# A change to a kernel

A Trainium2 kernel in Tile for eight cores. Each change is traced through the code before it is run; then its result is given, and at the end why.

## The reference

~~~python
import numpy as np
import jax
import jax.numpy as jnp
def _softmax(x, axis=-1):
    return jax.nn.softmax(x, axis=axis)
def _gelu(x):
    return jax.nn.gelu(x, approximate=True)
def _silu(x):
    return jax.nn.silu(x)
def _sigmoid(x):
    return jax.nn.sigmoid(x)
def _layernorm(x, axis=-1, eps=1e-05):
    m = jnp.mean(x, axis=axis, keepdims=True)
    v = jnp.var(x, axis=axis, keepdims=True)
    return (x - m) / jnp.sqrt(v + eps)
def _scatter_add(tgt, idx, src, axis=0):
    return tgt.at[idx].add(src)
def _segment_sum(src, seg, n):
    return jax.ops.segment_sum(src, seg, n)
kernel_name = 'mk_macaron_d1_jaxref_r8_df00b2'
def setup_float32(seed: int=0):
    np.random.seed(seed)
    _w = jnp.asarray
    def _L0_attn_setup():
        import jax, jax.numpy as jnp
        import numpy as np
        D_MODEL = 128
        key = jax.random.key(0)
        k1, k2, k3, k4 = jax.random.split(key, 4)
        B, T, D, E = (8, 256, 128, 128)
        x = jax.random.normal(k1, (B, T, D), dtype=jnp.float32)
        Wq = jax.random.normal(k2, (D, E), dtype=jnp.float32) * (1.0 / np.sqrt(D))
        Wk = jax.random.normal(k3, (D, E), dtype=jnp.float32) * (1.0 / np.sqrt(D))
        Wv = jax.random.normal(k4, (D, E), dtype=jnp.float32) * (1.0 / np.sqrt(D))
        return {'x': x, 'Wq': Wq, 'Wk': Wk, 'Wv': Wv}
    _L0_attn_in = _L0_attn_setup()
    def _L0_ffn_setup():
        import jax, jax.numpy as jnp
        import numpy as np
        B, S, H, NH, E, F = (4, 128, 128, 16, 8, 512)
        D = H // NH
        EPS = 1e-05
        def _layernorm(x, g, b):
            mu = jnp.mean(x, axis=-1, keepdims=True)
            var = jnp.var(x, axis=-1, keepdims=True)
            return (x - mu) * jax.lax.rsqrt(var + EPS) * g + b
        key = jax.random.key(0)
        ks = jax.random.split(key, 16)
        s = 0.02
        return {'x': jax.random.normal(ks[0], (B, S, H), jnp.float32), 'ln1_g': jnp.ones((H,), jnp.float32), 'ln1_b': jnp.zeros((H,), jnp.float32), 'ln2_g': jnp.ones((H,), jnp.float32), 'ln2_b': jnp.zeros((H,), jnp.float32), 'wq': jax.random.normal(ks[1], (H, H), jnp.float32) * s, 'bq': jnp.zeros((H,), jnp.float32), 'wk': jax.random.normal(ks[2], (H, H), jnp.float32) * s, 'bk': jnp.zeros((H,), jnp.float32), 'wv': jax.random.normal(ks[3], (H, H), jnp.float32) * s, 'bv': jnp.zeros((H,), jnp.float32), 'wo': jax.random.normal(ks[4], (H, H), jnp.float32) * s, 'bo': jnp.zeros((H,), jnp.float32), 'gate_w': jax.random.normal(ks[5], (H, E), jnp.float32) * s, 'gate_b': jnp.zeros((E,), jnp.float32), 'w1': jax.random.normal(ks[6], (E, H, F), jnp.float32) * s, 'b1': jnp.zeros((E, F), jnp.float32), 'w2': jax.random.normal(ks[7], (E, F, H), jnp.float32) * s, 'b2': jnp.zeros((E, H), jnp.float32)}
    _L0_ffn_in = _L0_ffn_setup()
    _d = {'L0_attn_x': _L0_attn_in['x'], 'L0_attn_Wq': _L0_attn_in['Wq'], 'L0_attn_Wk': _L0_attn_in['Wk'], 'L0_attn_Wv': _L0_attn_in['Wv'], 'L0_ffn_ln1_g': _L0_ffn_in['ln1_g'], 'L0_ffn_ln1_b': _L0_ffn_in['ln1_b'], 'L0_ffn_ln2_g': _L0_ffn_in['ln2_g'], 'L0_ffn_ln2_b': _L0_ffn_in['ln2_b'], 'L0_ffn_wq': _L0_ffn_in['wq'], 'L0_ffn_bq': _L0_ffn_in['bq'], 'L0_ffn_wk': _L0_ffn_in['wk'], 'L0_ffn_bk': _L0_ffn_in['bk'], 'L0_ffn_wv': _L0_ffn_in['wv'], 'L0_ffn_bv': _L0_ffn_in['bv'], 'L0_ffn_wo': _L0_ffn_in['wo'], 'L0_ffn_bo': _L0_ffn_in['bo'], 'L0_ffn_gate_w': _L0_ffn_in['gate_w'], 'L0_ffn_gate_b': _L0_ffn_in['gate_b'], 'L0_ffn_w1': _L0_ffn_in['w1'], 'L0_ffn_b1': _L0_ffn_in['b1'], 'L0_ffn_w2': _L0_ffn_in['w2'], 'L0_ffn_b2': _L0_ffn_in['b2']}
    _x0 = _d['L0_attn_x']
    _d['L0_attn_x'] = jax.random.normal(jax.random.fold_in(jax.random.key(0), 1), (4, 512, 128), dtype=_x0.dtype)
    del _x0
    return _d
def reference_float32(L0_attn_x, L0_attn_Wq, L0_attn_Wk, L0_attn_Wv, L0_ffn_ln1_g, L0_ffn_ln1_b, L0_ffn_ln2_g, L0_ffn_ln2_b, L0_ffn_wq, L0_ffn_bq, L0_ffn_wk, L0_ffn_bk, L0_ffn_wv, L0_ffn_bv, L0_ffn_wo, L0_ffn_bo, L0_ffn_gate_w, L0_ffn_gate_b, L0_ffn_w1, L0_ffn_b1, L0_ffn_w2, L0_ffn_b2):
    def _L0_attn_ref(x, Wq, Wk, Wv):
        import jax, jax.numpy as jnp
        import numpy as np
        D_MODEL = 128
        T = x.shape[1]
        Q = x @ Wq
        K = x @ Wk
        V = x @ Wv
        scale = 1.0 / jnp.sqrt(jnp.asarray(D_MODEL, dtype=x.dtype))
        w = jnp.einsum('bte,bse->bts', Q, K) * scale
        causal = jnp.tril(jnp.ones((T, T), dtype=bool))
        w = jnp.where(causal, w, -jnp.inf)
        w = jax.nn.softmax(w, axis=-1)
        return w @ V
    def _L0_ffn_ref(x, ln1_g, ln1_b, ln2_g, ln2_b, wq, bq, wk, bk, wv, bv, wo, bo, gate_w, gate_b, w1, b1, w2, b2):
        import jax, jax.numpy as jnp
        import numpy as np
        B, S, H, NH, E, F = (4, 128, 128, 16, 8, 512)
        D = H // NH
        EPS = 1e-05
        def _layernorm(x, g, b):
            mu = jnp.mean(x, axis=-1, keepdims=True)
            var = jnp.var(x, axis=-1, keepdims=True)
            return (x - mu) * jax.lax.rsqrt(var + EPS) * g + b
        b, s, h = x.shape
        hn = _layernorm(x, ln1_g, ln1_b)
        q = (hn @ wq + bq).reshape(b, s, NH, D).transpose(0, 2, 1, 3)
        k = (hn @ wk + bk).reshape(b, s, NH, D).transpose(0, 2, 1, 3)
        v = (hn @ wv + bv).reshape(b, s, NH, D).transpose(0, 2, 1, 3)
        scores = jnp.einsum('bhqd,bhkd->bhqk', q, k) / jnp.sqrt(jnp.float32(D))
        attn = jax.nn.softmax(scores, axis=-1)
        o = jnp.einsum('bhqk,bhkd->bhqd', attn, v)
        o = o.transpose(0, 2, 1, 3).reshape(b, s, h)
        x = x + (o @ wo + bo)
        hn2 = _layernorm(x, ln2_g, ln2_b).reshape(-1, h)
        logits = hn2 @ gate_w + gate_b
        idx = jnp.argmax(logits, axis=-1)
        mid = jax.nn.relu(jnp.einsum('th,ehf->etf', hn2, w1) + b1[:, None, :])
        y = jnp.einsum('etf,efh->eth', mid, w2) + b2[:, None, :]
        moe = y[idx, jnp.arange(hn2.shape[0])]
        return x + moe.reshape(b, s, h)
    x = L0_attn_x
    x = x + 0.5 * _L0_ffn_ref(_layernorm(x, axis=-1), L0_ffn_ln1_g, L0_ffn_ln1_b, L0_ffn_ln2_g, L0_ffn_ln2_b, L0_ffn_wq, L0_ffn_bq, L0_ffn_wk, L0_ffn_bk, L0_ffn_wv, L0_ffn_bv, L0_ffn_wo, L0_ffn_bo, L0_ffn_gate_w, L0_ffn_gate_b, L0_ffn_w1, L0_ffn_b1, L0_ffn_w2, L0_ffn_b2)
    x = x + _L0_attn_ref(_layernorm(x, axis=-1), L0_attn_Wq, L0_attn_Wk, L0_attn_Wv)
    x = x + 0.5 * _L0_ffn_ref(_layernorm(x, axis=-1), L0_ffn_ln1_g, L0_ffn_ln1_b, L0_ffn_ln2_g, L0_ffn_ln2_b, L0_ffn_wq, L0_ffn_bq, L0_ffn_wk, L0_ffn_bk, L0_ffn_wv, L0_ffn_bv, L0_ffn_wo, L0_ffn_bo, L0_ffn_gate_w, L0_ffn_gate_b, L0_ffn_w1, L0_ffn_b1, L0_ffn_w2, L0_ffn_b2)
    return x
_drawn_inputs = setup_float32
def setup_float32(seed=0):
    import zlib
    import numpy as np
    out = dict(_drawn_inputs(seed))
    spreads = {'L0_ffn_ln1_g': (1.0, 0.6),
     'L0_ffn_ln1_b': (0.0, 0.8),
     'L0_ffn_ln2_g': (1.0, 0.2),
     'L0_ffn_ln2_b': (0.0, 0.403),
     'L0_ffn_bq': (0.0, 0.8),
     'L0_ffn_bk': (0.0, 0.8),
     'L0_ffn_bv': (0.0, 0.442),
     'L0_ffn_bo': (0.0, 0.1),
     'L0_ffn_gate_b': (0.0, 0.1),
     'L0_ffn_b1': (0.0, 0.45),
     'L0_ffn_b2': (0.0, 0.1)}
    factors = {'L0_ffn_wq': 8.0, 'L0_ffn_wk': 8.0, 'L0_ffn_wv': 7.476, 'L0_ffn_wo': 3.194}
    for name, (base, spread) in spreads.items():
        noise = np.random.default_rng([zlib.crc32(name.encode()), seed]).standard_normal(out[name].shape)
        drawn = base * np.exp(spread * noise) if base else spread * noise
        out[name] = jnp.asarray(drawn.astype(out[name].dtype))
    for name, factor in factors.items():
        out[name] = (out[name] * factor).astype(out[name].dtype)
    return out
def setup_inputs():
    return {k: jnp.asarray(v).astype(jnp.bfloat16) for k, v in setup_float32(0).items()}
def reference(**inputs):
    out = reference_float32(**{k: v.astype(jnp.float32) for k, v in inputs.items()})
    return jax.tree.map(lambda v: v.astype(jnp.bfloat16), out)
~~~

## The kernel

This version passes the check below.

~~~python
import math
import concourse.bass as bass
from concourse import mybir
from concourse.libnrt import (
    TRN2_NUM_CORES_PER_NODE as NODE,
    PhysicalAddress,
    get_dma_mask_from_physical,
    logical_to_physical_core_id,
)
from concourse.kernels.custom_comms.operand import DstId, remote_transfer
F32 = mybir.dt.float32
F16 = mybir.dt.float16
BF = mybir.dt.bfloat16
I32 = mybir.dt.int32
U32 = mybir.dt.uint32
A = mybir.ActivationFunctionType
O = mybir.AluOpType
X = mybir.AxisListType.X
EPS = 1e-5
SH = 0.25
NEG = -30000.0
C1 = 35.0
RMAX, RMIN = 1e30, 1e-30
TINY = 1e-37
ISQ8 = 1.0 / math.sqrt(8.0)
ISQ128 = 1.0 / math.sqrt(128.0)
NE = 8
def input_shard_spec():
    return {}
def _arms(tc, engines):
    for arm in tc.SwitchCoreId(engines, n=2 * NODE):
        yield arm, arm.logical % 8
def _send(cc, arm, rank, sem, src, dst, n_eng):
    base = arm.logical - arm.logical % 8
    pd = logical_to_physical_core_id(base + rank, arm.node_id_4, trn_type="TRN2")
    m = get_dma_mask_from_physical(arm.pa.phys, pd)
    es = [e for e in range(16) if m >> e & 1][:n_eng]
    assert len(es) == n_eng
    pa = PhysicalAddress.from_phys(pd)
    cc.remote_dma_fused(
        [
            remote_transfer(
                dst_ids=[DstId(rid=pa.rid, pnc=pa.pnc)],
                dma_engine_mask=sum(1 << e for e in es),
                remote_sem=sem.sem,
                src=src,
                dst=dst,
            )
        ]
    )
QC = [0, 2]
PH = [[0, 1], [2, 3]]
class Kern:
    def __init__(self, tc, ins, out, cp, wp, ps_s, ps_m, ps_v):
        self.tc, self.nc, self.ins, self.out = tc, tc.nc, ins, out
        self.cp, self.wp, self.ps_s, self.ps_m, self.ps_v = cp, wp, ps_s, ps_m, ps_v
    def mps(self, shape, dt=F32):
        return self.ps_m.tile(shape, dt, tag="m", name="m")
    def load(self):
        nc, tc, cp, ins = self.nc, self.tc, self.cp, self.ins
        p = lambda n: ins["L0_ffn_" + n]
        w = {n: cp.tile([128, 128], BF, name=n) for n in ("wk", "wq", "wv", "wo", "Wq", "Wk", "Wv")}
        self.w = w
        self.vb = cp.tile([128, 8], BF, name="vb")
        self.gw = cp.tile([128, 8], BF, name="gw")
        self.row = cp.tile([1, 128 + 8], BF, name="row")
        o = 0
        self.b1b = [cp.tile([128, 2048], BF, name=f"b1b{i}") for i in range(2)]
        self.b2n = cp.tile([8, 128], BF, name="b2n")
        self.bor, o = self.row[:, o : o + 128], o + 128
        self.gbr = self.row[:, o : o + 8]
        self.w1 = [cp.tile([128, 4, 512], BF, name=f"w1{i}") for i in range(2)]
        self.w2 = cp.tile([128, 8, 4, 128], BF, name="w2")
        one = lambda ap: ap.rearrange("(o n) -> o n", o=1)
        col = lambda eng, i, n: eng.dma_start(out=self.vb[:, i : i + 1], in_=p(n)[:].rearrange("(p o) -> p o", o=1))
        self.xb = [cp.tile([128, 128], BF, name=f"xb{i}") for i in range(4)]
        xd = ins["L0_attn_x"]
        S, C, G = nc.sync, nc.scalar, nc.gpsimd
        col(C, 0, "ln1_g")
        col(C, 1, "ln1_b")
        col(C, 4, "bq")
        nc.scalar.preload_act_table_set("natural_log_exp_and_others")
        for arm, r in _arms(tc, [mybir.EngineType.SP]):
            h = r & 1
            for i, b in enumerate((h, 1 - h, 2 + h, 3 - h)):
                S.dma_start(out=self.xb[i][:], in_=xd[r // 2, b * 128 : b * 128 + 128, :])
        for n in ("wq", "wk", "wv"):
            S.dma_start(out=w[n][:], in_=p(n)[:, :])
        col(S, 2, "ln2_g")
        col(S, 3, "ln2_b")
        for i in range(2):
            S.dma_start(out=self.w1[i][:], in_=p("w1")[4 * i : 4 * i + 4, :, :].rearrange("e h f -> h e f"))
            S.dma_start(out=self.b1b[i][:], in_=one(p("b1")[4 * i : 4 * i + 4, :].flatten()).to_broadcast([128, 2048]))
        S.dma_start(out=w["wo"][:], in_=p("wo")[:, :])
        col(S, 5, "bv")
        S.dma_start(out=self.bor, in_=one(p("bo")[:]))
        S.dma_start(out=self.gw[:], in_=p("gate_w")[:, :])
        S.dma_start(out=self.gbr, in_=one(p("gate_b")[:]))
        S.dma_start(out=self.w2[:], in_=p("w2")[:, :, :].rearrange("e (p c) h -> p e c h", c=4))
        S.dma_start(out=self.b2n[:], in_=p("b2")[:, :])
        for n in ("Wq", "Wk", "Wv"):
            S.dma_start(out=w[n][:], in_=ins["L0_attn_" + n][:, :])
    def consts(self):
        nc, tc, cp = self.nc, self.tc, self.cp
        G, V = nc.gpsimd, nc.vector
        self.warm = cp.tile([128, 512], F16, name="warm")
        V.memset(self.warm[:], 0.0)
        self.eps = cp.tile([128, 2], F32, name="epst")
        V.memset(self.eps[:, 0:1], EPS)
        V.memset(self.eps[:, 1:2], EPS * EPS)
        self.mc1 = cp.tile([128, 1], F32, name="mc1")
        V.memset(self.mc1[:], -C1)
        self.mh2 = cp.tile([128, 4], F32, name="mh2")
        V.memset(self.mh2[:], -0.5)
        self.one1 = cp.tile([1, 128], F16, name="one1")
        V.memset(self.one1[:], 1.0)
        self.onesh = cp.tile([1, 128], F16, name="onesh")
        V.memset(self.onesh[:], 1.0 / (128.0 * SH))
        self.R = cp.tile([128, 68], F32, name="R")
        V.memset(self.R[:], 1.0)
        self.vaug = [[cp.tile([128, 8, 2, 9], F16, name=f"vaug{f}{c}") for c in range(4)] for f in range(2)]
        self.vaug2 = [cp.tile([128, 129], F16, name=f"vaug2{c}") for c in range(4)]
        for c in range(4):
            V.memset(self.vaug[0][c][:], 1.0)
        self.ident = cp.tile([128, 128], F16, name="ident")
        G.memset(self.ident[:], 1.0)
        G.affine_select(out=self.ident[:], in_=self.ident[:], compare_op=O.is_equal, fill=0.0, base=0, pattern=[[-1, 128]], channel_multiplier=1)
        mk = cp.tile([128, 4, 4], F32, name="mk")
        G.memset(mk[:], ISQ8)
        G.affine_select(out=mk[:], in_=mk[:], compare_op=O.is_ge, fill=0.0, base=0, pattern=[[-8, 4], [-32, 4]], channel_multiplier=1)
        G.affine_select(out=mk[:], in_=mk[:], compare_op=O.is_ge, fill=0.0, base=7, pattern=[[8, 4], [32, 4]], channel_multiplier=-1)
        self.mj = cp.tile([128, 4], F32, name="mj")
        self.vec = cp.tile([128, 6], F32, name="vec")
        self.g1, self.b1, self.g2, self.b2, self.bq, self.bv = (self.vec[:, i : i + 1] for i in range(6))
        V.tensor_reduce(self.mj[:], mk[:], axis=X, op=O.add)
    def consts1(self):
        G = self.nc.gpsimd
        G.tensor_copy(self.vec[:, 0:2], self.vb[:, 0:2])
        G.tensor_copy(self.vec[:, 4:5], self.vb[:, 4:5])
    def consts2(self):
        nc, tc, cp = self.nc, self.tc, self.cp
        G, V = nc.gpsimd, nc.vector
        G.tensor_copy(self.vec[:, 2:4], self.vb[:, 2:4])
        self.identb = cp.tile([128, 128], BF, name="identb")
        G.tensor_copy(self.identb[:], self.ident[:])
        self.iot = cp.tile([128, 8], F32, name="iot")
        G.iota(self.iot[:], pattern=[[1, 8]], base=0, channel_multiplier=0, allow_small_or_imprecise_dtypes=True)
        self.mask0 = cp.tile([128, 2, 2, 128], F16, name="mask0")
        G.memset(self.mask0[:], 0.0)
        for i in range(2):
            G.affine_select(out=self.mask0[:, i, i, :], in_=self.mask0[:, i, i, :], compare_op=O.is_ge, fill=NEG, base=0, pattern=[[1, 128]], channel_multiplier=-1)
        for arm, r in _arms(tc, [mybir.EngineType.Pool]):
            h = r & 1
            G.memset(self.mask0[:, 0, 1, :], NEG if h else 0.0)
            G.memset(self.mask0[:, 1, 0, :], 0.0 if h else NEG)
        for c in range(4):
            G.memset(self.vaug2[c][:], 1.0)
            G.memset(self.vaug[1][c][:], 1.0)
    def warm_up(self, k):
        for i in range(k):
            n = 2 if i == k - 1 else 1
            self.nc.tensor.matmul(self.V[:, 0:n, :], lhsT=self.warm[:, 0:128], rhs=self.warm[:, 0 : n * 160], start=True, stop=True, skip_group_check=True)
    def prep_attn2(self):
        nc, cp = self.nc, self.cp
        t = self.mps([128, 2, 128], BF)
        nc.tensor.transpose(t[:, 0, :], self.w["Wq"][:], self.identb[:])
        nc.tensor.transpose(t[:, 1, :], self.w["Wk"][:], self.identb[:])
        wt = cp.tile([128, 2, 128], BF, name="wqkT")
        nc.vector.tensor_copy(wt[:], t[:])
        a = self.mps([128, 128])
        nc.tensor.matmul(a[:], lhsT=wt[:, 0, :], rhs=wt[:, 1, :], start=True, stop=True)
        self.A2 = cp.tile([128, 128], F16, name="A2")
        nc.vector.tensor_scalar(self.A2[:], a[:], ISQ128, None, op0=O.mult)
    def prep_out(self):
        nc, cp = self.nc, self.cp
        b = self.mps([1, 128])
        nc.tensor.matmul(b[:], lhsT=self.vb[:, 5:6], rhs=self.w["wo"][:], start=True, stop=False)
        nc.tensor.matmul(b[:], lhsT=self.one1[:, 0:1], rhs=self.bor, start=False, stop=True)
        self.bo2 = cp.tile([1, 128], F16, name="bo2")
        nc.vector.tensor_copy(self.bo2[:], b[:])
    def prep_moe(self):
        nc, cp = self.nc, self.cp
        d = cp.tile([128, 1], F32, name="dcol")
        nc.gpsimd.tensor_scalar(d[:], self.b2, 1.0 / SH, None, op0=O.mult)
        nc.gpsimd.tensor_tensor(d[:], d[:], self.g2, op=O.subtract)
        nc.gpsimd.tensor_scalar(d[:], d[:], 1.0 / 128.0, None, op0=O.mult)
        D = cp.tile([128, 128], F16, name="Dm")
        nc.gpsimd.tensor_scalar(D[:], self.ident[:], self.g2, d[:], op0=O.mult, op1=O.add)
        self.W1 = [cp.tile([128, 512], F16, name=f"W1s{e}") for e in range(8)]
        self.GW = cp.tile([128, 8], F16, name="GWs")
        for e in range(8):
            c = self.mps([128, 512])
            nc.tensor.matmul(c[:], lhsT=D[:], rhs=self.w1[e // 4][:, e % 4, :], start=True, stop=True)
            nc.vector.scalar_tensor_tensor(self.W1[e][:], self.b1b[e // 4][:, e % 4 * 512 : e % 4 * 512 + 512], 1.0 / (128.0 * SH), c[:], op0=O.mult, op1=O.add)
            yield
        g = self.mps([128, 8])
        nc.tensor.matmul(g[:], lhsT=D[:], rhs=self.gw[:], start=True, stop=False)
        nc.tensor.matmul(g[:], lhsT=self.onesh[:], rhs=self.gbr, start=False, stop=True)
        nc.vector.tensor_copy(self.GW[:], g[:])
        self.prep_attn2()
        self.prep_out()
        yield
    def stats(self, mv, src, n=128):
        nc = self.nc
        st = self.wp.tile([128, 6], F32, tag="st", name="st", bufs=6)
        nc.vector.bn_stats(st[0:n], src)
        nc.vector.bn_aggr(mv, st[0:n])
    def rstd(self, out, var, n=128, k=1, double=False, act=True):
        nc = self.nc
        l = self.wp.tile([128, 4], F32, tag="ln", name="ln", bufs=8)[0:n, 0:k]
        if act:
            bias = self.eps[0:n, 1:2] if double else self.eps[0:n, 0:1]
            nc.scalar.activation(l, var, A.Ln, scale=1.0 + EPS if double else 1.0, bias=bias)
            nc.scalar.activation(out, l, A.Exp, scale=-0.5)
        else:
            if double:
                nc.vector.tensor_scalar(l, var, 1.0 + EPS, EPS * EPS, op0=O.mult, op1=O.add)
            else:
                nc.vector.tensor_scalar(l, var, EPS, None, op0=O.add)
            nc.gpsimd.tensor_tensor(out, l, self.mh2[0:n, 0:k], op=O.pow)
    def new_ffn(self, f, xs, qc, tag=""):
        cp = self.cp
        s = type("S", (), {})()
        s.f, s.xs, s.qc = f, xs, qc
        s.kT = [cp.tile([128, 128], F16, name=f"kT{tag}{f}{c}") for c in range(4)]
        s.Q = [cp.tile([128, 4, 128], F16, name=f"Q{tag}{f}{t}") for t in range(len(qc))]
        s.h0 = [cp.tile([128, 128], F32, name=f"h0{tag}{f}{t}") for t in range(len(qc))]
        s.tag = tag
        s.started = [False] * 2
        s.st = {}
        return s
    def front_stats(self, s, cs, act):
        k = len(cs)
        mv = self.cp.tile([128, k, 2], F32, name=f"mvf{s.tag}{s.f}{cs[0]}")
        r = self.cp.tile([128, k], F32, name=f"rf{s.tag}{s.f}{cs[0]}")
        r0 = self.cp.tile([128, k], F32, name=f"r0f{s.tag}{s.f}{cs[0]}")
        for i, c in enumerate(cs):
            self.stats(mv[:, i, :], s.xs[c])
            s.st[c] = (mv[:, i, 0:1], r[:, i : i + 1], r0[:, i : i + 1])
        self.rstd(r[:], mv[:, :, 1], k=k, double=True, act=act)
        self.rstd(r0[:], mv[:, :, 1], k=k, act=act)
    def front(self, s, c, act):
        nc, wp = self.nc, self.wp
        x = s.xs[c]
        mu, r1, r0 = s.st[c]
        xn = wp.tile([128, 128], F16, tag="xnf", name="xnf", bufs=4)
        nc.vector.tensor_scalar(xn[:], x, mu, r1, op0=O.subtract, op1=O.mult)
        tp = self.mps([128, 128], F16)
        nc.tensor.transpose(tp[:], xn[:], self.ident[:])
        hnT = wp.tile([128, 128], F16, tag="hnT", name="hnT", bufs=3)
        if act:
            nc.scalar.activation(hnT[:], tp[:], A.Identity, scale=self.g1, bias=self.b1)
        else:
            nc.vector.tensor_scalar(hnT[:], tp[:], self.g1, self.b1, op0=O.mult, op1=O.add)
        qt = s.qc.index(c) if c in s.qc else None
        n = 128 if qt is not None else 0
        kq = self.mps([128, 2, 128])
        if n:
            nc.tensor.matmul(kq[:, 0, 0:n], lhsT=self.w["wq"][:], rhs=hnT[:, 0:n], start=True, stop=True)
        nc.tensor.matmul(kq[:, 1, :], lhsT=self.w["wk"][:], rhs=hnT[:], start=True, stop=True)
        if n:
            nc.vector.scalar_tensor_tensor(
                s.Q[qt][:], kq[:, 0, 0:n].unsqueeze(1).to_broadcast([128, 4, n]), self.bq,
                self.mj[:].unsqueeze(2).to_broadcast([128, 4, n]), op0=O.add, op1=O.mult,
            )
        if act:
            nc.scalar.copy(s.kT[c][:], kq[:, 1, :])
        else:
            nc.vector.tensor_copy(s.kT[c][:], kq[:, 1, :])
        v = self.mps([128, 128])
        nc.tensor.matmul(v[:], lhsT=hnT[:], rhs=self.w["wv"][:], start=True, stop=True)
        nc.vector.tensor_copy(self.vaug[s.f][c][:, :, :, 0:8], v[:].rearrange("p (a h d) -> p a h d", h=2, d=8))
        if n:
            nc.gpsimd.tensor_scalar(s.h0[qt][:], x[0:n], mu[0:n], r0[0:n], op0=O.subtract, op1=O.mult)
    def exp_step(self, s, qt, c, gp):
        nc, wp = self.nc, self.wp
        pv = self.pv[qt]
        if not s.started[qt]:
            s.started[qt] = True
            nc.vector.memset(self.V[:, qt, :], TINY)
        S = self.ps_s.tile([128, 2, 512], F32, tag="S", name="S")
        for gg in range(2):
            rows = slice(32 * (2 * gp + gg), 32 * (2 * gp + gg) + 32)
            nc.tensor.matmul(S[:, gg, :], lhsT=s.kT[c][rows, :], rhs=s.Q[qt][rows, :, :].rearrange("p j q -> p (j q)"), start=True, stop=True)
        P = wp.tile([128, 8, 128], BF, tag="P", name="P", bufs=6)
        nc.scalar.activation(P[:].rearrange("p h q -> p (h q)"), S[:].rearrange("p g q -> p (g q)"), A.Exp, bias=self.mc1[:])
        va = self.vaug[s.f][c][:].rearrange("p a h e -> p a (h e)")
        for i in range(8):
            pr, hp = 4 * gp + i // 2, i % 2
            nc.tensor.matmul(pv[:, pr, 9 * hp : 9 * hp + 9], lhsT=P[:, i, :], rhs=va[:, pr, 8 * hp : 8 * hp + 9], start=False, stop=False, skip_group_check=True)
    def steps(self, s, qt, cs):
        for c in cs:
            for gp in (0, 1):
                self.exp_step(s, qt, c, gp)
                yield
    def tail(self, s, qt, dst, act, n_act, wide=False, hook=None, hook2=None):
        nc, wp = self.nc, self.wp
        pv = self.pv[qt % 2]
        c0 = s.f * 32 + qt % 2 * 16
        rec = self.R[:, c0 : c0 + 16].rearrange("p (a h) -> p a h", h=2)
        nc.vector.reciprocal(rec, pv[:, :, 8:10])
        on = wp.tile([128, 8, 2, 8], F16, tag="on", name="on")
        nc.vector.tensor_tensor(on[:], pv.rearrange("p a (h e) -> p a h e", h=2)[:, :, :, 0:8], rec.unsqueeze(3).to_broadcast([128, 8, 2, 8]), op=O.mult)
        pr = self.mps([128, 128])
        nc.tensor.matmul(pr[:], lhsT=self.one1[:], rhs=self.bo2[:], start=True, stop=False)
        tp = self.mps([128, 128], F16)
        nc.tensor.transpose(tp[:], on[:].rearrange("p a h d -> p (a h d)"), self.ident[:])
        oT = wp.tile([128, 128], F16, tag="oT", name="oT")
        nc.vector.tensor_copy(oT[:], tp[:])
        nc.tensor.matmul(pr[:], lhsT=oT[:], rhs=self.w["wo"][:], start=False, stop=True)
        xff = wp.tile([128, 128], F32, tag="xff", name="xff")
        nc.vector.tensor_tensor(xff[:], pr[:], s.h0[qt][:], op=O.add)
        yield
        mv = wp.tile([128, 2], F32, tag="mv2", name="mv2")
        self.stats(mv[:], xff[:])
        r2 = wp.tile([128, 1], F32, tag="r2", name="r2")
        self.rstd(r2[:], mv[:, 1:2], act=act)
        xn2 = wp.tile([128, 128], F16, tag="xn2", name="xn2")
        nc.vector.tensor_scalar(xn2[:], xff[:], mv[:, 0:1], r2[:], op0=O.subtract, op1=O.mult)
        tp2 = self.mps([128, 128], F16)
        nc.tensor.transpose(tp2[:], xn2[:], self.ident[:])
        xsT = wp.tile([128, 128], F16, tag="xsT", name="xsT")
        nc.vector.tensor_scalar(xsT[:], tp2[:], SH, None, op0=O.add)
        yield
        eb = 2 if wide else 1
        mids = {}
        def mid(e0):
            m = self.ps_s.tile([128, 2, 4, 128], F32, tag="S", name="S") if wide else self.mps([128, 1, 4, 128])
            for i in range(eb):
                for c in range(4):
                    nc.tensor.matmul(m[:, i, c, :], lhsT=self.W1[e0 + i][:, c::4], rhs=xsT[:], start=True, stop=True)
            mids[e0] = m
        lg = self.mps([128, 8])
        nc.tensor.matmul(lg[:], lhsT=xsT[:], rhs=self.GW[:], start=True, stop=True)
        mid(0)
        if wide:
            mid(2)
        lgs = wp.tile([128, 8], F32, tag="lgs", name="lgs")
        nc.vector.tensor_copy(lgs[:], lg[:])
        mx = wp.tile([128, 8], F32, tag="mx", name="mx")
        nc.vector.max(mx[:], lgs[:])
        ix = wp.tile([128, 8], U32, tag="ix", name="ix")
        nc.vector.max_index(ix[:], mx[:], lgs[:])
        ixf = wp.tile([128, 1], F32, tag="ixf", name="ixf")
        nc.gpsimd.tensor_copy(ixf[:], ix[:, 0:1])
        mh = wp.tile([128, 8], F32, tag="mh", name="mh")
        nc.gpsimd.tensor_scalar(mh[:], self.iot[:], ixf[:], 0.5, op0=O.is_equal, op1=O.mult)
        base = wp.tile([128, 128], F32, tag="base", name="base")
        nc.vector.scalar_tensor_tensor(base[:], xff[:], 0.5, s.xs[s.qc[qt]], op0=O.mult, op1=O.add)
        mh16 = wp.tile([128, 8], F16, tag="mh16", name="mh16")
        nc.gpsimd.tensor_copy(mh16[:], mh[:])
        acc = base
        if hook:
            hook()
        yield
        for e0 in range(0, 8, eb):
            m = mids[e0]
            mr = wp.tile([128, eb, 4, 128], F16, tag="mr%d" % eb, name="mr", bufs=3)
            k = e0 // eb
            if (k + 1) * n_act // (8 // eb) > k * n_act // (8 // eb):
                nc.scalar.activation(mr[:], m[:], A.Relu)
            else:
                nc.vector.tensor_scalar(mr[:], m[:], 0.0, None, op0=O.max)
            if not wide and e0 < 7:
                mid(e0 + 1)
            elif wide and e0 + 4 < 8:
                mid(e0 + 4)
            y = self.mps([128, eb, 128])
            for i in range(eb):
                for c in range(4):
                    nc.tensor.matmul(y[:, i, :], lhsT=mr[:, i, c, :], rhs=self.w2[:, e0 + i, c, :], start=(c == 0), stop=(c == 3))
            for i in range(eb):
                e = e0 + i
                nxt = dst if e == 7 else wp.tile([128, 128], F32, tag="acc", name="acc", bufs=4)[:]
                nc.vector.scalar_tensor_tensor(nxt, y[:, i, :], mh[:, e : e + 1], acc[:], op0=O.mult, op1=O.add)
                acc = nxt
            if e0 == 0:
                mt = self.mps([8, 128], F16)
                nc.tensor.transpose(mt[:], mh16[:], self.ident[:])
                mhT = wp.tile([8, 128], F16, tag="mhT", name="mhT")
                nc.vector.tensor_copy(mhT[:], mt[:])
            if e0 == 4 and hook2:
                hook2()
            if e0 == 2:
                bs = self.mps([128, 128])
                nc.tensor.matmul(bs[:], lhsT=mhT[:], rhs=self.b2n[:], start=True, stop=True)
                a2 = wp.tile([128, 128], F32, tag="acc", name="acc", bufs=4)
                nc.vector.tensor_tensor(a2[:], bs[:], acc, op=O.add)
                acc = a2[:]
            yield
    def attn2_x(self, c, act):
        nc, wp = self.nc, self.wp
        x = self.x1[c][:]
        mv = wp.tile([128, 2], F32, tag="mvf", name="mvf", bufs=4)
        r = wp.tile([128, 1], F32, tag="r1f", name="r1f", bufs=4)
        self.stats(mv[:], x)
        self.rstd(r[:], mv[:, 1:2], act=act)
        xn = wp.tile([128, 128], F16, tag="xnf", name="xnf", bufs=4)
        nc.vector.tensor_scalar(xn[:], x, mv[:, 0:1], r[:], op0=O.subtract, op1=O.mult)
        tp = self.mps([128, 128], F16)
        nc.tensor.transpose(tp[:], xn[:], self.ident[:])
        nc.vector.tensor_copy(self.xT[c][:], tp[:])
    def attn2(self, ph, act):
        nc, wp = self.nc, self.wp
        x1 = self.x1
        cs = PH[ph]
        for c in cs:
            self.attn2_x(c, act)
            yield
        nq = 128 * len(cs)
        GT = wp.tile([128, 256], F16, tag="GT", name="GT")
        for i, c in enumerate(cs):
            g = self.mps([128, 128])
            nc.tensor.matmul(g[:], lhsT=self.A2[:], rhs=self.xT[c][:], start=True, stop=True)
            nc.vector.tensor_copy(GT[:, i * 128 : i * 128 + 128], g[:])
        ks = list(range(cs[-1] + 1))
        P = wp.tile([128, 4, 256], BF, tag="P2", name="P2")
        Ss = []
        for kp in (cs,) if ph == 0 else (PH[0], cs):
            S = self.mps([128, 2, 256])
            Ss.append((kp, S))
            diag = kp is cs
            if diag:
                nc.tensor.matmul(S[:].rearrange("p a b -> p (a b)"), lhsT=self.ident[:], rhs=self.mask0[:].rearrange("p a b q -> p (a b q)"), start=True, stop=False, skip_group_check=True)
            for i, k in enumerate(kp):
                nc.tensor.matmul(S[:, i, :], lhsT=self.xT[k][:], rhs=GT[:], start=not diag, stop=True, skip_group_check=True)
        for c in cs:
            v = self.mps([128, 128])
            nc.tensor.matmul(v[:], lhsT=self.xT[c][:], rhs=self.w["Wv"][:], start=True, stop=True)
            nc.vector.tensor_copy(self.vaug2[c][:, 0:128], v[:])
        for kp, S in Ss:
            nc.scalar.activation(P[:, kp[0] : kp[0] + 2, :], S[:], A.Exp)
        yield
        for i, c in enumerate(cs):
            o = self.mps([128, 129])
            for k in ks:
                nc.tensor.matmul(o[:], lhsT=P[:, k, i * 128 : i * 128 + 128], rhs=self.vaug2[k][:], start=(k == 0), stop=(k == ks[-1]))
            rec = self.R[:, 64 + c : 65 + c]
            nc.vector.reciprocal(rec, o[:, 128:129])
            nc.vector.scalar_tensor_tensor(self.x2[c][:], o[:, 0:128], rec, x1[c][:], op0=O.mult, op1=O.add)
            yield
    def forward(self):
        nc, tc, cp = self.nc, self.tc, self.cp
        self.x1 = [cp.tile([128, 128], F32, name=f"x1{c}") for c in range(4)]
        self.x2 = [cp.tile([128, 128], F32, name=f"x2{c}") for c in range(4)]
        self.xT = [cp.tile([128, 128], F16, name=f"xT{c}") for c in range(4)]
        res = [cp.tile([128, 128], BF, name=f"res{t}") for t in range(2)]
        allr = [cp.tile([128, 8, 128], BF, name=f"allr{t}") for t in range(2)]
        bad = cp.tile([1, 1], F32, name="bad")
        allf = cp.tile([1, 8], F32, name="allf")
        x1 = self.x1
        xdst = [x1[1][:], x1[3][:]]
        self.V = self.ps_v.tile([128, 2, 160], F32, name="V")
        self.pv = [self.V[:, i, :].rearrange("p (a e) -> p a e", e=20) for i in range(2)]
        self.warm_up(36)
        with tc.collective(replica_groups=[list(range(8))], shared_outs=xdst + [a[:] for a in allr] + [allf[:]], sems=5) as cc:
            def send1(qt):
                for arm, r in _arms(tc, [mybir.EngineType.Pool]):
                    _send(cc, arm, r ^ 1, cc.sems[qt], x1[QC[qt]][:], xdst[qt], 16)
            def send_flag():
                hi = cp.tile([128, 68], F32, name="f_hi")
                lo = cp.tile([128, 68], F32, name="f_lo")
                nc.gpsimd.tensor_scalar(hi[:], self.R[:], RMAX, None, op0=O.is_gt)
                nc.gpsimd.tensor_scalar(lo[:], self.R[:], RMIN, None, op0=O.is_lt)
                nc.gpsimd.tensor_tensor(hi[:], hi[:], lo[:], op=O.add)
                nc.vector.tensor_reduce(lo[:, 0:1], hi[:], axis=X, op=O.max)
                nc.gpsimd.tensor_reduce(bad[:], lo[:, 0:1], axis=mybir.AxisListType.XYZWC, op=O.max)
                for arm, r in _arms(tc, [mybir.EngineType.Pool]):
                    _send(cc, arm, 0, cc.sems[4], bad[:], allf[:, r : r + 1], 1)
            flag = cp.tile([1, 1], I32, name="flag")
            self.flag = flag
            def take_flags():
                for arm, r in _arms(tc, [mybir.EngineType.Pool]):
                    if r == 0:
                        cc.wait_inc(cc.sems[4], 8, acquire=[allf[:]])
                        nc.gpsimd.tensor_reduce(flag[:], allf[:], axis=mybir.AxisListType.XYZWC, op=O.max)
                    else:
                        nc.gpsimd.memset(flag[:], 0)
            def send2(qt):
                for arm, r in _arms(tc, [mybir.EngineType.Pool]):
                    _send(cc, arm, 0, cc.sems[2 + qt], res[qt][:], allr[qt][:, r, :], NE)
            xs1 = [t[:] for t in self.xb]
            s1 = self.new_ffn(0, xs1, QC)
            s2 = self.new_ffn(1, [t[:] for t in self.x2], QC)
            def chain1(qt, act, n_act, fact, wide=False):
                while "prep" not in done:
                    yield
                yield from self.tail(s1, qt, x1[QC[qt]][:], act, n_act, wide)
                send1(qt)
                yield
                while qt and f"a{qt - 1}" not in done:
                    yield
                cc.wait_inc(cc.sems[qt], 16, acquire=[xdst[qt]])
                yield from self.attn2(qt, act)
                done.add(f"a{qt}")
                self.front_stats(s2, PH[qt], fact)
                for c in PH[qt]:
                    self.front(s2, c, fact)
                    yield
            def chain2(qt, act, n_act, wide):
                yield from self.tail(s2, qt, res[qt][:], act, n_act, wide, *((send_flag, take_flags) if qt else ()))
                send2(qt)
                yield
            def chain_prep():
                self.front_stats(s1, [1, 2, 3], True)
                for c in (1, 2, 3):
                    self.front(s1, c, False)
                    yield
                self.consts2()
                g = self.prep_moe()
                while next(g, "end") != "end":
                    next(g, "end")
                    yield
            done, live = set(), []
            def start(name, gen):
                live.append((name, gen))
                next(gen)
            def tick():
                for it in list(live):
                    if next(it[1], "end") == "end":
                        live.remove(it)
                        done.add(it[0])
            def exps(s, items):
                for qt, cs, need, after in items:
                    while not all(n in done for n in need):
                        tick()
                    for _ in self.steps(s, qt, cs):
                        tick()
                    for name, g in after:
                        start(name, g())
            self.front_stats(s1, [0], True)
            self.front(s1, 0, True)
            start("prep", chain_prep())
            C = [lambda q=q, a=a: chain1(q, *a) for q, a in enumerate(((False, 0, False), (False, 2, True, True)))]
            D = [lambda q=q, a=a: chain2(q, *a) for q, a in enumerate(((False, 0, False), (True, 2, True)))]
            exps(s1, [(0, [0], [], []), (0, [1, 2, 3], [], [("c0", C[0])]), (1, range(4), [], [("c1", C[1])])])
            exps(s2, [(0, [0, 1], ["c0"], []), (0, [2, 3], ["c1"], [("d0", D[0])]), (1, range(4), [], [("d1", D[1])])])
            while live:
                tick()
            for arm, r in _arms(tc, [mybir.EngineType.Pool, mybir.EngineType.SP]):
                if r == 0:
                    for qt in range(2):
                        n, lo = 128, 256 * qt
                        cc.wait_inc(cc.sems[2 + qt], 8 * NE, acquire=[allr[qt][:]])
                        for h in range(2):
                            nc.sync.dma_start(
                                out=self.out[:, lo + h * n : lo + h * n + n, :].rearrange("b p f -> p b f"),
                                in_=allr[qt][:, h::2, :],
                            )
    def safe_softmax(self, S, nk, m0, P):
        nc, wp = self.nc, self.wp
        m = wp.tile([128, 2], F32, tag="sm", name="sm")
        nc.vector.tensor_reduce(m[:, 0:m0], S, axis=X, op=O.max)
        n = wp.tile([128, 2], F32, tag="sn", name="sn")
        nc.vector.tensor_scalar(n[:, 0:m0], m[:, 0:m0], -1.0, None, op0=O.mult)
        for i in range(m0):
            nc.scalar.activation(P[:, i, :], S[:, i, :], A.Exp, bias=n[:, i : i + 1])
    def safe_T(self, P, nk):
        nc, wp = self.nc, self.wp
        t = self.mps([128, 4, 128], F16)
        for c in range(nk):
            nc.tensor.transpose(t[:, c, :], P[:, c * 128 : c * 128 + 128], self.ident[:])
        T = wp.tile([128, 4, 128], F16, tag="sT", name="sT")
        nc.vector.tensor_copy(T[:, 0:nk, :], t[:, 0:nk, :])
        return T
    def safe_ffn(self, s, dst, after):
        nc, wp = self.nc, self.wp
        self.front_stats(s, [0, 1, 2, 3], True)
        for c in range(4):
            self.front(s, c, False)
        for qt in range(4):
            pv = self.pv[qt % 2]
            nc.vector.memset(self.V[:, qt % 2, :], 0.0)
            for pr in range(8):
                S = self.ps_s.tile([128, 2, 512], F32, tag="S", name="S")
                for hp in range(2):
                    g, j = pr // 2, pr % 2 * 2 + hp
                    rows = slice(32 * g, 32 * g + 32)
                    for c in range(4):
                        nc.tensor.matmul(S[:, hp, c * 128 : c * 128 + 128], lhsT=s.Q[qt][rows, j, :], rhs=s.kT[c][rows, :], start=True, stop=True)
                P = wp.tile([128, 2, 512], F16, tag="sP", name="sP")
                self.safe_softmax(S[:], 512, 2, P)
                for hp in range(2):
                    T = self.safe_T(P[:, hp, :], 4)
                    for c in range(4):
                        va = self.vaug[s.f][c][:].rearrange("p a h e -> p a (h e)")
                        nc.tensor.matmul(pv[:, pr, 9 * hp : 9 * hp + 9], lhsT=T[:, c, :], rhs=va[:, pr, 8 * hp : 8 * hp + 9], start=False, stop=False, skip_group_check=True)
            for _ in self.tail(s, qt, dst(qt), True, 0):
                pass
            after(qt)
    def safe(self):
        nc, tc, cp, wp = self.nc, self.tc, self.cp, self.wp
        rows = [0, 1, 2, 3]
        xd = self.ins["L0_attn_x"]
        v = nc.values_load(self.flag[0:1, 0:1], min_val=0, max_val=2)
        with tc.If(v != 0):
            mask = cp.tile([128, 128], F32, name="smask")
            nc.gpsimd.memset(mask[:], 0.0)
            nc.gpsimd.affine_select(out=mask[:], in_=mask[:], compare_op=O.is_ge, fill=NEG, base=0, pattern=[[-1, 128]], channel_multiplier=1)
            xs = [cp.tile([128, 128], BF, name=f"sx{c}") for c in rows]
            s1 = self.new_ffn(0, [t[:] for t in xs], rows, "s")
            s2 = self.new_ffn(1, [t[:] for t in self.x2], rows, "s")
            with tc.For_i(0, 4, 1) as b:
                for c in rows:
                    nc.sync.dma_start(out=xs[c][:], in_=xd[bass.ds(b, 1), c * 128 : c * 128 + 128, :].rearrange("b p f -> p (b f)"))
                self.safe_ffn(s1, lambda qt: self.x1[qt][:], lambda qt: None)
                for c in rows:
                    self.attn2_x(c, True)
                    t = self.mps([128, 128])
                    nc.tensor.matmul(t[:], lhsT=self.xT[c][:], rhs=self.w["Wv"][:], start=True, stop=True)
                    nc.vector.tensor_copy(self.vaug2[c][:, 0:128], t[:])
                    g = self.mps([128, 128])
                    nc.tensor.matmul(g[:], lhsT=self.A2[:], rhs=self.xT[c][:], start=True, stop=True)
                    GT = wp.tile([128, 128], F16, tag="sG", name="sG")
                    nc.vector.tensor_copy(GT[:], g[:])
                    S = self.ps_s.tile([128, 2, 512], F32, tag="S", name="S")
                    for k in range(c + 1):
                        nc.tensor.matmul(S[:, 0, k * 128 : k * 128 + 128], lhsT=GT[:], rhs=self.xT[k][:], start=True, stop=True)
                    diag = S[:, 0, c * 128 : c * 128 + 128]
                    nc.vector.tensor_tensor(diag, diag, mask[:], op=O.add)
                    nk = 128 * (c + 1)
                    P = wp.tile([128, 2, 512], F16, tag="sP", name="sP")
                    self.safe_softmax(S[:, 0:1, 0:nk], nk, 1, P[:, 0:1, 0:nk])
                    T = self.safe_T(P[:, 0, :], c + 1)
                    o = self.mps([128, 129])
                    for k in range(c + 1):
                        nc.tensor.matmul(o[:], lhsT=T[:, k, :], rhs=self.vaug2[k][:], start=(k == 0), stop=(k == c))
                    rec = wp.tile([128, 1], F32, tag="srec", name="srec")
                    nc.vector.reciprocal(rec[:], o[:, 128:129])
                    nc.vector.scalar_tensor_tensor(self.x2[c][:], o[:, 0:128], rec[:], self.x1[c][:], op0=O.mult, op1=O.add)
                ro = [wp.tile([128, 128], BF, tag="sro", name="sro", bufs=4) for _ in rows]
                self.safe_ffn(
                    s2,
                    lambda qt: ro[qt][:],
                    lambda qt: nc.sync.dma_start(out=self.out[bass.ds(b, 1), qt * 128 : qt * 128 + 128, :].rearrange("b p f -> p (b f)"), in_=ro[qt][:]),
                )
def kernel(tc, ins, outs):
    nc = tc.nc
    PS = bass.MemoryType.PSUM
    with (
        tc.tile_pool(name="cp", bufs=1) as cp,
        tc.tile_pool(name="wp", bufs=2) as wp,
        tc.tile_pool(name="ps_s", bufs=2, space=PS) as ps_s,
        tc.tile_pool(name="ps_m", bufs=3, space=PS) as ps_m,
        tc.tile_pool(name="ps_v", bufs=1, space=PS) as ps_v,
    ):
        k = Kern(tc, ins, outs[0], cp, wp, ps_s, ps_m, ps_v)
        k.consts()
        k.load()
        k.consts1()
        k.forward()
        k.safe()
~~~

## The check

Each version is built for the chip and then run in the instruction-level simulator with its race detector on. The run must end, and the outputs must be finite and agree with the reference within bounds. A version can fail by a data race, a semaphore race, a deadlock, NaN or inf, wrong values, a read of memory that it has not written, or a refusal by the build. The simulator fills memory that was never written with NaN and refuses most reads of bytes that still belong to an earlier tile. Tile gives a tile its slot at its first write; tiles of one tag take their slots in the order in which the code first writes them, while other ready work may be reordered; a deadlock over slots is found when the kernel is built.

## Change 1, to the kernel above

~~~diff
--- before.py
+++ after.py
@@ -125,7 +125,7 @@
         self.ident = cp.tile([128, 128], F16, name="ident")
         G.memset(self.ident[:], 1.0)
         G.affine_select(out=self.ident[:], in_=self.ident[:], compare_op=O.is_equal, fill=0.0, base=0, pattern=[[-1, 128]], channel_multiplier=1)
-        mk = cp.tile([128, 4, 4], F32, name="mk")
+        mk = self.mk = cp.tile([128, 4, 4], F32, name="mk")
         G.memset(mk[:], ISQ8)
         G.affine_select(out=mk[:], in_=mk[:], compare_op=O.is_ge, fill=0.0, base=0, pattern=[[-8, 4], [-32, 4]], channel_multiplier=1)
         G.affine_select(out=mk[:], in_=mk[:], compare_op=O.is_ge, fill=0.0, base=7, pattern=[[8, 4], [32, 4]], channel_multiplier=-1)
@@ -223,7 +223,7 @@
         s = type("S", (), {})()
         s.f, s.xs, s.qc = f, xs, qc
         s.kT = [cp.tile([128, 128], F16, name=f"kT{tag}{f}{c}") for c in range(4)]
-        s.Q = [cp.tile([128, 4, 128], F16, name=f"Q{tag}{f}{t}") for t in range(len(qc))]
+        s.Q = [cp.tile([128, 4 if tag else 16, 128], F16, name=f"Q{tag}{f}{t}") for t in range(len(qc))]
         s.h0 = [cp.tile([128, 128], F32, name=f"h0{tag}{f}{t}") for t in range(len(qc))]
         s.tag = tag
         s.started = [False] * 2
@@ -259,10 +259,12 @@
             nc.tensor.matmul(kq[:, 0, 0:n], lhsT=self.w["wq"][:], rhs=hnT[:, 0:n], start=True, stop=True)
         nc.tensor.matmul(kq[:, 1, :], lhsT=self.w["wk"][:], rhs=hnT[:], start=True, stop=True)
         if n:
-            nc.vector.scalar_tensor_tensor(
-                s.Q[qt][:], kq[:, 0, 0:n].unsqueeze(1).to_broadcast([128, 4, n]), self.bq,
-                self.mj[:].unsqueeze(2).to_broadcast([128, 4, n]), op0=O.add, op1=O.mult,
-            )
+            for g in range(1 if s.tag else 4):
+                mk = self.mj[:] if s.tag else self.mk[:, g, :]
+                nc.vector.scalar_tensor_tensor(
+                    s.Q[qt][:, 4 * g : 4 * g + 4, :], kq[:, 0, 0:n].unsqueeze(1).to_broadcast([128, 4, n]), self.bq,
+                    mk.unsqueeze(2).to_broadcast([128, 4, n]), op0=O.add, op1=O.mult,
+                )
         if act:
             nc.scalar.copy(s.kT[c][:], kq[:, 1, :])
         else:
@@ -280,8 +282,8 @@
             nc.vector.memset(self.V[:, qt, :], TINY)
         S = self.ps_s.tile([128, 2, 512], F32, tag="S", name="S")
         for gg in range(2):
-            rows = slice(32 * (2 * gp + gg), 32 * (2 * gp + gg) + 32)
-            nc.tensor.matmul(S[:, gg, :], lhsT=s.kT[c][rows, :], rhs=s.Q[qt][rows, :, :].rearrange("p j q -> p (j q)"), start=True, stop=True)
+            h = 4 * (2 * gp + gg)
+            nc.tensor.matmul(S[:, gg, :], lhsT=s.kT[c][:], rhs=s.Q[qt][:, h : h + 4, :].rearrange("p j q -> p (j q)"), start=True, stop=True)
         P = wp.tile([128, 8, 128], BF, tag="P", name="P", bufs=6)
         nc.scalar.activation(P[:].rearrange("p h q -> p (h q)"), S[:].rearrange("p g q -> p (g q)"), A.Exp, bias=self.mc1[:])
         va = self.vaug[s.f][c][:].rearrange("p a h e -> p a (h e)")
~~~

### Trace

1. The diff, hunk by hunk.
 - `consts`: `mk` is also kept as `self.mk`, a [128, 4, 4] F32 tile in `cp`.
 - `new_ffn`: for an empty `tag`, `s.Q` grows from [128, 4, 128] to [128, 16, 128] F16. For tag `"s"` it stays at 4.
 - `front`: one `scalar_tensor_tensor` becomes four (one for the safe path), each writing slots `4 * g : 4 * g + 4` of `s.Q[qt]`, with mask `self.mk[:, g, :]` or `self.mj[:]`.
 - `exp_step`: the score matmul uses all 128 rows of `kT[c]` and slots `h : h + 4` with `h = 4 * (2 * gp + gg)`. `S` keeps its shape and tag.

2. Who writes `self.mk`? `G.memset(mk[:], ISQ8)` and two `affine_select` lines on GpSimd, in `consts`. `k.consts()` runs before `k.forward()`, so every read in `front` follows these writes in the code, and Tile records the read-after-write dependency from GpSimd to VectorE. The tile has its own name in the pool `cp` with one buffer, and the only other tile so named is none. The bytes are written, under that name, before the first read.

3. What does `mk[p, a, b]` hold? The first select, `pattern=[[-8, 4], [-32, 4]]`, `channel_multiplier=1`, keeps ISQ8 where p - 8a - 32b >= 0. The second, with base 7 and opposite signs, keeps it where p - 8a - 32b <= 7. With the outer pattern entry on the first free axis, `mk[p, a, b]` is nonzero for partitions 8a + 32b to 8a + 32b + 7, which is head a + 4b.
 Is the order of the pattern really outer first? `V.tensor_reduce(self.mj[:], mk[:], axis=X, op=O.add)` sums the innermost axis. The passing kernel uses `mj[p, j]` on 32-row groups to select head j inside the group, so the summed axis must be the 32-step one. With the opposite order `mj[:, j]` would mark a whole group of 32 rows, and three of the four j slots in each row slice would be empty. The safe path's `s.Q[qt][rows, j, :]` with `j = pr % 2 * 2 + hp` needs the same reading. So axis 1 is the place within the group and axis 2 is the group.

4. What does the new `front` loop write? Slot 4g + b receives (q + bq) * `mk[:, g, b]`.
 - g = 0: `mk[:, 0, :]` has b = 0, 1, 2, 3, so slots 0, 1, 2, 3 hold heads 0, 4, 8, 12.
 - g = 1: slots 4, 5, 6, 7 hold heads 1, 5, 9, 13.
 - g = 3: slots 12, 13, 14, 15 hold heads 3, 7, 11, 15.
 In general slot 4g + b holds head g + 4b. Whether this matters depends on the consumer.

5. What does `exp_step` expect? For gp = 0, gg = 0, `h` = 0 and `S[:, 0, j*128 + q]` is the score of slot j. K is contracted over all 128 partitions, and the mask zeroes all but one head's eight rows, so slot j gives the complete score of whichever head it holds: 0, 4, 8, 12.
 `P` flattens (gg, j) to i = 4gg + j. The value matmul uses `pr, hp = 4 * gp + i // 2, i % 2`, and `va[:, pr, 8 * hp : 8 * hp + 9]` holds V of head 2*pr + hp = 8gp + i.
 - gp = 0, i = 0: scores of head 0, values of head 0. Match.
 - gp = 0, i = 1: slot 1, scores of head 4, values of head 1. Mismatch.
 - gp = 0, i = 5: slot 5, head 5 on both sides. Match.
 - gp = 1, i = 0: slot 8, g = 2, b = 0, scores of head 2, values of head 8. Mismatch.
 - gp = 1, i = 7: slot 15, head 15 on both sides. Match.
 Does `vaug` permute its heads to compensate? `v[:].rearrange("p (a h d) -> p a h d", h=2, d=8)` keeps columns in natural order, and `wo` is used unpermuted in `tail`. Nothing undoes it: heads 0, 5, 10 and 15 are right and the other twelve attend with another head's weights.

6. Could the error stay inside the bounds? `wq` and `wk` are multiplied by 8 and the biases have spread 0.8, so the heads' attention distributions are sharply different. `wv` and `wo` are also enlarged, so the output projection is a sizeable part of `xff`. The changed `xff` also feeds `nc.vector.max_index`, which picks the expert, and both FFNs use the same `front`. The error does not stay small.

7. Do other failures come first? Shapes: out [128, 4, 128], in0 a PSUM broadcast [128, 4, 128], in1 an SBUF broadcast of [128, 4] to the same. Only one tensor input lies in PSUM, which meets the Trainium skill's PSUM page: two PSUM tensor inputs would make the second read as zeros. All operands start at partition 0, so neither the quadrant hold nor the SBUF pair hazard arises.

8. Matmul legality: lhsT [128, 128] F16, rhs [128, 512] F16, output `S[:, gg, :]` of 512 F32, exactly one 2 KiB bank. The contraction covers one full row group, so the two matmuls are not in different row tiles. `start=True` on each touches only its own bank.

9. Reads of `Q`: the four writes fill slots 0 to 15 for both entries of `QC`, and `h` takes 0, 4, 8, 12, so no slot is read unwritten. Tile orders the extra writes before the matmuls. The three extra reads of `kq` come before ScalarE or VectorE reads `kq[:, 1, :]`, and Tile serializes the two engines' accesses to that bank.

10. Space: four tiles each grow by 12 * 128 * 2 = 3072 bytes per partition, 12 KiB in all. The `cp` tiles come to roughly 91 KB and `wp` to about 42 KB, against about 208 KiB usable. No refusal there.

11. NaN or the fallback: each slot's score is a genuine score of some head in the same range as before, so with `bias=self.mc1[:]` the exponentials and their row sums stay in the range that the passing kernel meets. The denominator column comes from the same `P`, so every row is normalised. `self.R` stays between `RMIN` and `RMAX`, the flag is 0, and the safe path does not recompute the answer.

12. Weighing: no race, semaphore, space or legality fault appears. The certain fault on every schedule is the transposed mask index, `self.mk[:, g, :]`, whose first free axis is the place within a group, while `exp_step` takes slot 4g + j as head 4g + j. The run should end with finite outputs that disagree with the reference.

Verdict before the run: it gives wrong values (chance of passing: 3 in 100).

### Result

The version gave wrong values.

~~~text
AssertionError: relative error 6.938144e-01 > 2e-2
assert 0.6938144482936587 < 0.02
~~~

## Trying a fix

Steps 4 and 5 found this fault: `self.mk[:, g, :]` indexes the place within a group, so slot 4g + b holds head g + 4b while `exp_step` pairs it with values of head 4g + b. The relative error 6.938144e-01 against the bound 2e-2 fits twelve mispaired heads. The mask has to be indexed by group on its last axis.

~~~diff
--- before.py
+++ after.py
@@ -261,5 +261,5 @@
         if n:
             for g in range(1 if s.tag else 4):
-                mk = self.mj[:] if s.tag else self.mk[:, g, :]
+                mk = self.mj[:] if s.tag else self.mk[:, :, g]
                 nc.vector.scalar_tensor_tensor(
                     s.Q[qt][:, 4 * g : 4 * g + 4, :], kq[:, 0, 0:n].unsqueeze(1).to_broadcast([128, 4, n]), self.bq,
~~~

`self.mk[:, :, g]` is [128, 4] with a step of four elements, nonzero at place j only for head j + 4g, so slot 4g + j holds head 4g + j, the head whose values `exp_step` uses. The full contraction then adds only zeros from the other heads' rows. Slots, tiles and space stay the same. The one new thing is a strided mask read broadcast over q, an ordinary access pattern, so the risk is small. Chance of passing: 95 in 100.

The patched version passed the check.

The run confirms that indexing the mask by group on its last axis brings the outputs within the bounds; the patched version was not run on a chip. The patch cures the fault, adds no ordering and gives up no part of the change: the full 128-row contraction and the sixteen slots stay. The safe path's `self.mj[:]` needs no mending, and no other printed place slices `self.mk`.

## Why change 1 failed

The rule comes from the patterns that build `mk`: axis 1 is the place within a group and axis 2 the group, while `exp_step` takes the slots as heads in natural order. So a slice for group g has to fix the last axis. Before the change, `mj`, summed over that axis, left the choice of group to the 32-row slice. On a chip (not run) the same instructions would pair the same wrong heads.

The trace in hindsight. The trace's verdict was right. Steps 3 to 5 decided it: the axes of `mk`, the slots as filled, and the slots as consumed. One side remark is false. Step 8 says "The contraction covers one full row group"; by the Trainium skill's TensorE page a row group is a 32-row strip, so 128 rows cover all four. The bank argument there still holds. Step 6's "sharply different" was a judgement from the weight factors, and the measured error settles that the bounds are exceeded. Step 11 presumed an unraised flag; no message prints it, but it is likely, since the safe path uses `self.mj[:]` and would have recomputed the output.

To carry over. When a reduced mask is replaced by slices of the tile it was summed from, work out which index each free axis carries from the pattern's steps, then compare the slot order written with the slot order the consuming matmuls assume.
